# A change to a kernel

A Trainium2 kernel in raw Bass. Each change is traced through the code before it is run; then its result is given, and at the end why.

## The inputs

From the reference program:

~~~python
kernel_name = 'mk_adaln_d1_jaxref_r4_884b7f'
~~~

The reference program's inputs, by name, type and shape:

~~~text
L0_attn_x: float32 [2, 1024, 512]
L0_attn_Wq: float32 [512, 2048]
L0_attn_Wk: float32 [512, 512]
L0_attn_Wv: float32 [512, 512]
L0_attn_Wo: float32 [2048, 512]
L0_ffn_w_gate_up: float32 [4096, 512]
L0_ffn_w_proj: float32 [512, 2048]
L0_c: float32 [2, 512]
L0_wmod: float32 [512, 3072]
~~~

## The kernel

This version passes the check below. Parts that the changes do not touch are left out, as marked.

~~~python
from contextlib import ExitStack
import concourse.bass as bass
import numpy as np
from concourse import mybir
ALU = mybir.AluOpType
ACT = mybir.ActivationFunctionType
AX = mybir.AxisListType
F32 = mybir.dt.float32
F32R = mybir.dt.float32r
BF16 = mybir.dt.bfloat16
P = 128
B, S, E = 2, 1024, 512
T = B * S
H, KVH, D = 32, 8, 64
GQ = H // KVH
HID = 4 * E
QG = 64
CT = E // P
NCH = T // 512
ST = S // P
# ... lines 21 to 34 left out
    def __init__(self, eng, sem, base=0):
        self.eng, self.sem, self.base, self.n = eng, sem, base, 0
# ... lines 37 to 51 left out
def prologue(nc, x, c, wmod, ident_in, gates_dram, ident, modT, hT_hi, hT_lo, prefetch):
    with ExitStack() as ctx:
        sb = lambda n, s, d: ctx.enter_context(nc.sbuf_tensor(n, s, d))
        sem = lambda n: ctx.enter_context(nc.semaphore(n))
# ... lines 56 to 69 left out
        ps = ctx.enter_context(nc.psum_tensor("ps_a", [P, 8, 512], F32))
# ... lines 71 to 75 left out
        gate_in = sem("a_gate_in")
        silu_done, c_turned, cs_ready = sem("a_silu"), sem("a_cT"), sem("a_cs")
        mod_done, gates_mm, modT_done, gates_done, gates_out = (
            sem("a_mod"), sem("a_gmm"), sem("a_modT"), sem("a_gates"), sem("a_gout"))
        graw_copied = sem("a_graw")
        link_dve, var_ready, sqrt_done = sem("a_link"), sem("a_var"), sem("a_sqrt")
        xn_ready, tr_done, h_ready, split_done = sem("a_xn"), sem("a_tr"), sem("a_h"), sem("a_split")
        block = ctx.enter_context(nc.Block())
        def modulate(act, n):
            b = n * B // NCH
            cols = slice(512 * n, 512 * n + 512)
            if n == 0:
                act.wait_ge(modT_done, 2)
            for k in range(CT):
# ... lines 90 to 95 left out
                act.activation(hT_hi[:, k, cols], h, ACT.Identity, bias=bias, scale=scale).then_inc(h_ready, 1)
        @block.sync
        def _(sp):
            sp.dma_start(c_rows[:], c.rearrange("b (k p) -> (b k) p", p=P)).then_inc(c_in, 16)
            sp.dma_start(ident[:], ident_in).then_inc(id_in, 16)
# ... lines 101 to 117 left out
            for v in range(2):
                for n in range(NCH):
                    sp.dma_start(gates_dram[v, n:n + 1, :], graw[n * B // NCH:n * B // NCH + 1, v, :]).then_inc(gates_out, 16)
            sp.wait_ge(gates_out, 16 * 2 * NCH)
# ... lines 122 to 132 left out
        def _(dve):
# ... lines 134 to 153 left out
            def split(n):
                cols = slice(512 * n, 512 * n + 512)
# ... lines 156 to 165 left out
            dve.tensor_copy(cs[:], ps[:, C_BANK, 0:B * CT]).then_inc(cs_ready, 1)
# ... lines 167 to 181 left out
            dve.tensor_copy(graw[:], ps[0:B, 6:8, :]).then_inc(graw_copied, 1)
# ... lines 183 to 186 left out
            dve.scalar_tensor_tensor(out=graw[:], in0=graw[:], scalar=0.25, in1=gsgn[:], op0=ALU.max,
                                     op1=ALU.mult).then_inc(gates_done, 1)
        @block.tensor
        def _(pe):
# ... lines 191 to 215 left out
            pe.transpose(ps[:, C_BANK, 0:B * CT], cs_rows[:], ident[0:B * CT, 0:B * CT]).then_inc(c_turned, 1)
# ... lines 217 to 228 left out
BIG = [7, 6, 5, 4]
TILES = [(p, i, j) for p in range(4) for i in (BIG[p], 7 - BIG[p]) for j in range(i + 1)]
NT = len(TILES)
PAIRS = 8
LAG = 2
P_RING = 3
S_BANK, T_BANK, O_BANK, X_BANK = 0, 4, 6, 7
ROWS = [(0, 0), (0, 1), (0, 2), (0, 3), (1, 0), (1, 1), (1, 2), (1, 3)]
# ... lines 237 to 247 left out
DEN_COLS = 32
# ... lines 249 to 253 left out
class Events:
    def __init__(self, sem, amounts, here):
        self.sem, self.per = sem, sum(amounts)
        self.upto = [sum(amounts[:n + 1]) for n in range(len(amounts))]
        self.early = self.per - sum(amounts[:here]) if here is not None else 0
    def await_(self, eng, g, n):
        n, more = n % len(self.upto), n // len(self.upto)
        value = g * self.per + (self.upto[n] + self.early + more * self.per)
        if not (isinstance(value, int) and value <= 0):
            eng.wait_ge(self.sem, value)
WN = GQ * D + 2 * D
def load_weights(sp, wq, wk, wv, w_raw, w_in, g):
    for w, at, n in ((wq, 0, GQ * D), (wk, GQ * D, D), (wv, GQ * D + D, D)):
        src = w.rearrange("(k p) (g n) -> g p k n", p=P, g=KVH)
        sp.dma_start(w_raw[:, :, at:at + n], src[bass.ds(g, 1)].rearrange("g p k n -> (g p) k n")).then_inc(w_in, 16)
def attention(nc, wq, wk, wv, w_gu, w_p, consts_in, w_in, w_raw, cos, sin, mask, ident, hT_hi, hT_lo, ot_dram, rden_dram,
              tern_gu, tern_p):
    with ExitStack() as ctx:
        sb = lambda n, s, d: ctx.enter_context(nc.sbuf_tensor(n, s, d))
        sem = lambda n: ctx.enter_context(nc.semaphore("b_" + n))
# ... lines 274 to 280 left out
        q_hl = sb("q_hl", [P, GQ, S], F32R)
        k_hh = sb("k_hh", [P, B, S], F32R)
        k_l0 = sb("k_l0", [P, B, S], F32R)
        v_hl = sb("v_hl", [P, B, ST, P], F32R)
        p_32 = sb("p_32", [P, 2, GQ, 9 * P], F32)
        p_hi = sb("p_hi", [P, P_RING, 512], F32R)
# ... lines 287 to 293 stand in the diff
        rd_turned = sb("rd_turned", [P, 2, DEN_COLS], F32)
        wf = sb("wf", [P, UW], F32)
        w_abs = sb("w_abs", [P, UW], BF16)
# ... lines 297 to 300 left out
        above = sb("above", [P, NG], F32)
        ps = ctx.enter_context(nc.psum_tensor("ps_b", [P, 8, 512], F32))
        consts_ready, pads_ready, k_scaled, whi_ready, w_ready = [sem(n) for n in (
# ... lines 304 to 317 stand in the diff
        rows_s = Events(s_ready, [1] * RB, RB - ROWS_BEFORE)
# ... lines 319 to 326 stand in the diff
        V = [n for n, x in enumerate(X_USES) if x[0] == "v"]
        V_HERE = len([n for n in V if n < X_HERE])
        kv_vt, kv_lo = [Events(s, [1] * len(KV), KV_HERE) for s in (vt_ready, k_ready)]
        kv_hi = Events(khi_ready, [2] * len(KV), KV_HERE)
        v_high = Events(vhi_ready, [1] * len(V), V_HERE)
# ... lines 332 to 335 left out
        buf_swap = [Events(swapped[i], [32 if X_USES[n][0] == "kv" else 64 for n in BUF[i]], BUF_HERE[i]) for i in range(2)]
        buf_sum = [Events(rotated[i], [1] * len(BUF[i]), BUF_HERE[i]) for i in range(2)]
        q_high = [Events(qhi_ready[i], [1] * len(QBUF[i]), QBUF_HERE[i]) for i in range(2)]
# ... lines 339 to 345 stand in the diff
                                                   dif_ready, mag_ready, tern_ready)]
        splits_in = Events(w_in, [48], 0)
        splits_scaled, splits_hi, splits_lo = [Events(s, [1], 0) for s in (k_scaled, whi_ready, w_ready)]
        half = [slice(0, D), slice(D, P)]
        class Body:
# ... lines 351 to 354 left out
            def rows(self, T, delay):
                out = []
                for r in range(RB):
                    at = r // 8 * 9 + ROW_AT[r % 8] + delay
                    ranges = (-1, KVH - 2) if r // 8 == PAIRS - 1 else (0, KVH - 1)
# ... lines 360 to 377 left out
            def pairs(self, T, delay):
                return [(self.g - back if back else self.g, n) for n in range(PAIRS) for back in range(2)
                        if 9 * n + delay - STEPS * back == T and self.holds(back, 0, KVH - 1)]
# ... lines 381 to 383 left out
            def blocks(self, T, delay):
                out = []
                for n in range(2 * PAIRS):
                    end = 9 * (n // 2) + (8 if n % 2 else BIG[n // 2 % 4])
                    for back in range(2):
                        if end + delay - STEPS * back == T and self.holds(back, 0, KVH - 1):
                            out.append((self.g - back if back else self.g, n))
                return out
# ... lines 392 to 405 left out
        def tile_of(T):
            p, i, j = TILES[T % NT]
            big = i == BIG[p]
            return T // NT, p % 2, i, j, (j if big else BIG[p] + 1 + j), 2 * (T // 9) + (0 if big else 1)
        def row_of(r):
            pair, k = divmod(r, 8)
# ... lines 412 to 425 left out
        def unit_of(g, u, gu, down):
            if u < 4:
                return gu[bass.ds(g, 1), u].rearrange("g p d -> (g p) d")
            return down[bass.ds(g, 1), u - 4].rearrange("g p r h -> (g p) r h")
# ... lines 430 to 433 left out
            return q[:, 0:4:3, :] if kind == "qx" else q[:, 1:3, :]
        def kv_cols(part):
            return slice(part * 512, part * 512 + 512)
# ... lines 437 to 442 stand in the diff
                blocks_o.await_(sp, g, n)
                sp.dma_start(o_low[:, n % 2, :], o_sb[D:P, n % 2, :]).then_inc(o_shifted[n % 2], 16)
            def store(g, n):
                pair, small = divmod(n, 2)
# ... lines 447 to 453 stand in the diff
                uses_done.await_(sp, g, n)
                for i in range(2 if kind == "kv" else 4):
                    sp.dma_start(rot_x[32 * i:32 * i + 32, buf, :],
                                 rot_s[32 * (i ^ 1):32 * (i ^ 1) + 32, buf, :]).then_inc(swapped[buf], 16)
            def place(g, n):
                kind, unit, hp, _ = X_USES[n]
                buf = buf_of(n)
                q_low[buf].await_(sp, g, QBUF[buf].index(n))
                for h in range(2):
                    for at, src in ((half[0], rot_s), (half[1], rot_x)):
# ... lines 464 to 478 stand in the diff
                sp.dma_start(to, unit_tile(u, w_hat)).then_inc(tern_out, 16)
            def step(body, T):
                for g, n in body.blocks(T, LAG + 1):
                    shift(g, n)
                for g, n, _ in body.uses(T, 5, kinds=("kv", "qx", "qy")):
# ... lines 484 to 498 stand in the diff
                    sp.wait_ge(w_ready, body.g + 1)
                    load_weights(sp, wq, wk, wv, w_raw, w_in, body.g + 1)
# ... lines 501 to 506 stand in the diff
            pe.wait_ge(consts_ready, 2)
            pe.wait_ge(pads_ready, 2)
            def await_x(g, n):
# ... lines 510 to 512 left out
            def project(g, n, k):
# ... lines 514 to 518 left out
                at = GQ * D if kind == "kv" else part * P
                w = slice(at, at + P)
# ... lines 521 to 560 left out
            def turn(g, T):
                unit, parity, i, j, column, block_ = tile_of(T)
# ... lines 563 to 569 left out
            def values(g, T):
                unit, parity, i, j, column, block_ = tile_of(T)
# ... lines 572 to 574 left out
                if j == 0:
                    blocks_o.await_(pe, g, block_ - 1)
# ... lines 577 to 595 left out
        def _(act):
            gu_g = w_gu.rearrange("(g u p) d -> g u p d", g=KVH, p=P)
            wp_g = w_p.rearrange("(u r p) (g h) -> g u p r h", u=2, p=P, g=KVH)
            act.wait_ge(consts_in, 48)
            act.copy(ident_r[:], ident[:]).then_inc(consts_ready, 1)
# ... lines 601 to 605 left out
            def copy_out(g, n):
                pair, small = divmod(n, 2)
                tiles_pv.await_(act, g, 9 * pair + (8 if small else BIG[pair % 4]))
                blocks_out[n % 2].await_(act, g, n // 2 - 1)
                act.copy(o_sb[:, n % 2, :], ps[:, O_BANK, :]).then_inc(o_copied, 1)
            def exponentials(g, r):
                unit, parity, i, h, column, k = row_of(r)
                rows_m.await_(act, g, r)
# ... lines 614 to 620 stand in the diff
                    k_cols = w_raw[:, :, GQ * D:GQ * D + D]
                    act.activation(k_cols, k_cols, ACT.Copy, scale=D ** -0.5).then_inc(k_scaled, 1)
                    splits_scaled.await_(act, body.g, 0)
# ... lines 624 to 627 left out
                for g, n in body.blocks(T, LAG):
                    copy_out(g, n)
                for g, r in body.rows(T, 1):
                    exponentials(g, r)
                for g, n, _ in body.uses(T, 4, kinds=("kv",)):
# ... lines 633 to 635 left out
                    act.copy(rot_c[D:P, buf, :], ps[D:P, X_BANK, :]).then_inc(vt_ready, 1)
                for g, n, _ in body.uses(T, 1, kinds=("v",)):
# ... lines 638 to 640 left out
                    act.copy(v_hl[:, unit, :, 0:D],
                             ps[:, X_BANK, :].rearrange("p (t d) -> p t d", d=D)).then_inc(vhi_ready, 1)
                for g, n, _ in body.uses(T, 8, kinds=("kv",)):
# ... lines 644 to 646 left out
                    for rows in half:
                        act.copy(k_hh[rows, unit, kv_cols(part)], rot_c[0:D, part, :]).then_inc(khi_ready, 1)
# ... lines 649 to 662 left out
        def _(dve):
# ... lines 664 to 675 left out
            def rotary_products(g, n):
# ... lines 677 to 679 left out
                rows = D if kind == "kv" else P
                if kind == "kv":
                    out = [r[0:rows, buf, :] for r in (rot_c, rot_s)]
                    src = ps[0:rows, X_BANK, :]
                    by = [t[0:rows, kv_cols(part)] for t in (cos, sin)]
                else:
                    out = [r[:, buf, :].rearrange("p (q c) -> p q c", q=2) for r in (rot_c, rot_s)]
                    src = ps[:, X_BANK, :].rearrange("p (q c) -> p q c", q=2)
                    by = [quarters(t[:], kind) for t in (cos, sin)]
                dve.tensor_tensor(out[0], src, by[0], ALU.mult)
                dve.tensor_tensor(out[1], src, by[1], ALU.mult).then_inc(x_used, 1)
            def step(body, T):
# ... lines 692 to 694 left out
                for g, r in body.rows(T, 1):
                    maximum(g, r)
                for g, n, _ in body.uses(T, 1, kinds=("v",)):
                    unit = X_USES[n][1]
                    v_high.await_(dve, g, V.index(n))
                    dve.tensor_tensor(v_hl[:, unit, :, D:P], ps[:, X_BANK, :].rearrange("p (t d) -> p t d", d=D),
                                      v_hl[:, unit, :, 0:D].bitcast(F32), ALU.subtract).then_inc(x_used, 1)
                for g, t in body.tile(T, 0):
                    low(g, t)
                for g, n in body.pairs(T, 0):
                    rows_p.await_(dve, g, 8 * n - 1)
# ... lines 706 to 712 stand in the diff
                    dve.tensor_reduce(gsum[:], w_abs[:].rearrange("p (g e) -> p g e", e=QG), AX.X,
                                      ALU.add).then_inc(gsum_ready, 1)
                for g, u in body.units(T, 5):
                    units_sum.await_(dve, g, u)
                    dve.tensor_scalar(gscale[:], gsum[:], 1.0 / QG, 1e-8, ALU.mult, ALU.max).then_inc(gscale_ready, 1)
                for g, u in body.units(T, 6):
                    units_scale.await_(dve, g, u)
                    dve.tensor_scalar(above[:], gscale[:], ROUND_HALF, None, ALU.mult).then_inc(above_ready, 1)
                for g, u in body.units(T, 7):
                    units_above.await_(dve, g, u)
                    units_out.await_(dve, g, u - 1)
                    dve.tensor_tensor(w_hat[:].rearrange("p (g e) -> p g e", e=QG), w_abs[:].rearrange("p (g e) -> p g e", e=QG),
                                      above[:].unsqueeze(2).broadcast_to([P, NG, QG]), ALU.is_gt).then_inc(picked, 1)
# ... lines 726 to 730 left out
        def _(pool):
            pool.memset(k_l0[D:P, :, :].bitcast(F32), 0.0).then_inc(pads_ready, 1)
            pool.wait_ge(pads_ready, 1)
            pool.memset(rd[:], 1.0).then_inc(pads_ready, 1)
            def step(body, T):
                for g, n in body.blocks(T, LAG + 3):
# ... lines 737 to 746 stand in the diff
                    pool.tensor_tensor(rot_c[0:rows, buf, :], rot_c[0:rows, buf, :], rot_x[0:rows, buf, :],
                                       ALU.add).then_inc(rotated[buf], 1)
                for g, n, _ in body.uses(T, 8, kinds=("kv",)):
                    _, unit, part, _ = X_USES[n]
                    kv_hi.await_(pool, g, KV.index(n))
                    pool.tensor_tensor(k_l0[0:D, unit, kv_cols(part)], rot_c[0:D, part, :],
                                       k_hh[0:D, unit, kv_cols(part)].bitcast(F32), ALU.subtract).then_inc(k_ready, 1)
# ... lines 754 to 759 left out
                for g, u in body.units(T, 8):
                    units_picked.await_(pool, g, u)
                    hat = w_hat[:].rearrange("p (g e) -> p g e", e=QG)
                    pool.tensor_tensor(hat, hat, gscale[:].unsqueeze(2).broadcast_to([P, NG, QG]), ALU.mult).then_inc(hat_ready, 1)
# ... lines 764 to 769 left out
                for g, u in body.units(T, 11):
                    units_mag.await_(pool, g, u)
                    units_sign.await_(pool, g, u)
                    pool.tensor_tensor(w_hat[:], w_hat[:], w_sign[:], ALU.mult).then_inc(tern_ready, 1)
            bodies(pool, step)
KT = H * D // P
MT = HID // P
HALF = 256
HT = HALF // P
PIECE = 4
PH = KT // PIECE
NPC = 2 * PH
RING = 2
O_RING = 4
# ... lines 784 to 796 stand in the diff
        free = sb("free", [P, 1], F32)
        w_tern = sb("w_tern_c", [P, 2, 1024], BF16)
        ident_b = sb("ident_b", [P, P], BF16)
        ps = ctx.enter_context(nc.psum_tensor("ps_c", [P, 2, HT, 512], F32))
        ps_t = ctx.enter_context(nc.psum_tensor("ps_t", [P, 2, 1024], BF16))
        wo_hi_ready, wo_ready, ohi_ready, olo_ready, piece_done, y_used, x2_ready = [sem("c_" + n) for n in (
            "wo_hi", "wo", "ohi", "olo", "piece_done", "y_used", "x2_ready")]
# ... lines 804 to 809 stand in the diff
            body(0, True)
            with eng.Fori(1, NCH) as n:
                body(n, False)
        @block.sync
        def _(sp):
            def load_wo(i):
                sp.dma_start(wo_raw[:, i % 2], wo[2 * i * P:2 * (i + 1) * P, :].rearrange("(k p) n -> p k n", p=P)).then_inc(wo_in[i % 2], 16)
# ... lines 817 to 822 stand in the diff
            def load_piece(n, s):
# ... lines 824 to 829 stand in the diff
                    dst = w_tern[:, u % 2].rearrange("p (r d) -> p r d", r=2)
                else:
                    src = wp_n[bass.ds(n, 1), :, u - GU_TERNS, :].rearrange("n p h -> (n p) h")
                    dst = w_tern[:, u % 2]
                sp.dma_start(dst, src).then_inc(tern_in[u % 2], 16)
            def body(n, first):
                for s in range(NPC):
                    i, p = divmod(s, PH)
                    if not (first and s < O_RING):
                        sp.wait_ge(olo_ready, n * NPC + (s + 1 - O_RING))
                    load_piece(n, s)
                    if s in TERN_AT:
                        u = TERN_AT.index(s)
                        if not (first and u < 2):
                            sp.wait_ge(turned, n * TERNS + (u - 1))
                        load_tern(n, u)
                    if first and s < PH - 1:
                        for j in (2 * s + 2, 2 * s + 3):
                            sp.wait_ge(wo_ready, j - 1)
                            load_wo(j)
                    if s == NPC - 1 or (s == PH - 1 and not first):
                        store(n, 0 if s > PH else 1)
            def store(n, i):
                n_ = n if i == 0 else n - 1
                sp.wait_ge(x2_ready, 2 * n + (1 if i == 0 else 0))
                sp.dma_start(x2_n[bass.ds(n_, 1), :, i].rearrange("n p t e -> (n p) t e"), x2[:, i]).then_inc(x2_out[i], 16)
            chunks(sp, body)
            store(NCH, 1)
            for i in range(2):
                sp.wait_ge(x2_out[i], 16 * (NCH + i))
        @block.tensor
        def _(pe):
            def body(n, first):
                for s in range(NPC):
                    i, p = divmod(s, PH)
                    if first and i == 0:
                        pe.wait_ge(wo_ready, 2 * (p + 1))
                    pe.wait_ge(olo_ready, n * NPC + (s + 1))
                    if p == 0 and not first:
                        pe.wait_ge(y_used, 2 * n + (i - 1))
                    for t in range(HT):
                        for k in range(PIECE):
                            hi = o_hi[:, s % RING, k, t * P:(t + 1) * P]
                            lo = o_lo[:, s % RING, k, t * P:(t + 1) * P]
                            kk = p * PIECE + k
                            pe.matmul(ps[:, i, t, :], hi, wo_hi[:, kk, :], start=(kk == 0), stop=False)
                            pe.matmul(ps[:, i, t, :], hi, wo_lo[:, kk, :], start=False, stop=False)
                            ins = pe.matmul(ps[:, i, t, :], lo, wo_hi[:, kk, :], start=False, stop=(kk == KT - 1))
                    ins.then_inc(piece_done, 1)
                    if s - TURN_LAG in TERN_AT:
                        turn(n, first, TERN_AT.index(s - TURN_LAG))
            def turn(n, first, unit):
# ... lines 882 to 888 left out
            chunks(pe, body)
        @block.scalar
        def _(act):
            act.copy(ident_b[:], ident[:]).then_inc(id_ready, 1)
            def output_weights(i):
                act.wait_ge(wo_in[i % 2], 16 * (i // 2 + 1))
                act.copy(wo_hi[:, 2 * i:2 * i + 2, :], wo_raw[:, i % 2]).then_inc(wo_hi_ready, 1)
            def body(n, first):
                for s in range(NPC):
# ... lines 898 to 904 stand in the diff
                    if s - COPY_LAG in TERN_AT:
                        copy_turned(n, TERN_AT.index(s - COPY_LAG))
                    if s % PH == 1:
                        load_rows(n, first, s // PH)
            x_n = x.rearrange("(n i t p) e -> n p i t e", n=NCH, i=2, p=P)
            def load_rows(n, first, i):
                if not first:
                    act.wait_ge(x2_ready, 2 * n + (i - 1))
                act.dma_start(ga[:, i], gates_dram[0, bass.ds(n, 1), :].broadcast_to([P, E])).then_inc(ga_in[i], 16)
                act.dma_start(xt[:, i], x_n[bass.ds(n, 1), :, i].rearrange("n p t e -> (n p) t e")).then_inc(x_in[i], 16)
            def copy_turned(n, unit):
                act.wait_ge(turned, n * TERNS + (unit + 1))
                if unit < GU_TERNS:
                    dst = gu_b.rearrange("p (n v r h c) -> p n v r h c", n=NCH, v=2, r=2, h=2)
                    dst = dst[:, bass.ds(n, 1), unit % 2, :, unit // 2].rearrange("p n r c -> p (n r) c")
                    src = ps_t[:, unit % 2, :].rearrange("p (r c) -> p r c", r=2)
                else:
                    j0 = (unit - GU_TERNS) * 8
                    dst = wp_b.rearrange("p (m n c) -> p n m c", m=MT, n=NCH)
                    dst = dst[:, bass.ds(n, 1), j0:j0 + 8, :].rearrange("p n m c -> p (n m) c")
                    src = ps_t[:, unit % 2, :].rearrange("p (m c) -> p m c", m=8)
                act.copy(dst, src).then_inc(tern_out, 1)
            chunks(act, body)
# ... lines 928 to 933 stand in the diff
                dve.wait_ge(wo_hi_ready, i + 1)
                dve.tensor_tensor(wo_lo[:, 2 * i:2 * i + 2, :], wo_raw[:, i % 2], wo_hi[:, 2 * i:2 * i + 2, :].bitcast(F32),
                                  ALU.subtract).then_inc(wo_ready, 1)
            def add_residual(n, first, i):
# ... lines 938 to 942 left out
                dve.wait_ge(piece_done, n_ * NPC + (i + 1) * PH)
                dve.tensor_tensor(x2[:, i], ps[:, i], ga[:, i].unsqueeze(1).broadcast_to([P, HT, E]), ALU.mult).then_inc(y_used, 1)
                dve.wait_ge(y_used, 2 * n_ + (i + 1))
                dve.tensor_tensor(x2[:, i], x2[:, i], xt[:, i], ALU.add).then_inc(x2_ready, 1)
            def body(n, first):
                for s in range(NPC):
                    if first and s < PH:
                        output_weights(2 * s)
                        output_weights(2 * s + 1)
                    dve.wait_ge(ohi_ready, n * NPC + (s + 1))
                    dve.tensor_tensor(o_lo[:, s % RING], o_raw[:, s % O_RING], o_hi[:, s % RING].bitcast(F32),
                                      ALU.subtract).then_inc(olo_ready, 1)
                    if s == PH:
                        add_residual(n, first, 0)
                    elif s == 0 and not first:
                        add_residual(n, False, 1)
# ... lines 959 to 961 left out
def feed_forward(nc, x2_dram, gates_dram, out, ident, modT, gu_bf, wp_bf, gu_f, wp_f):
    with ExitStack() as ctx:
        sb = lambda n, s, d: ctx.enter_context(nc.sbuf_tensor(n, s, d))
        sem = lambda n: ctx.enter_context(nc.semaphore(n))
        gu = gu_f.rearrange("p (m h k c) -> p m h k c", m=MT, h=2, k=CT)
        wp = wp_f.rearrange("p (m e) -> p m e", m=MT)
        gu_b = gu_bf.rearrange("p (m h k c) -> p m h k c", m=MT, h=2, k=CT)
        wp_b = wp_bf.rearrange("p (m e) -> p m e", m=MT)
# ... lines 970 to 992 left out
        ps = ctx.enter_context(nc.psum_tensor("ps_d", [P, 8, 512], F32))
        Y_BANK, G_BANK = 0, 4
        (gu_saved, wp_saved, gu_ready, wp_ready, gb_in, link_ln, link_rms, var_ready, sqrt_done, xn_ready, tr_done, h32_ready,
         h_split, h_ready, gate_ready, up_ready, sg_ready, a_ready, ahi_ready, alo_ready, used, sq_ready, ssq_ready,
         ssq_turned, rms_ready, rms_sqrt, mod_spread, mod_picked, y_used, out_ready, out_done, one_ready) = [
             sem("d_" + n) for n in (
# ... lines 999 to 1001 left out
        x2_in = [sem("d_x2_in0"), sem("d_x2_in1")]
        block = ctx.enter_context(nc.Block())
        def chunks(eng, body):
            body(0, 0, True, False)
            with eng.Fori(0, (NCH - 2) // 2) as i:
                body(2 * i + 1, 1, False, False)
                body(2 * i + 2, 0, False, False)
            body(NCH - 1, (NCH - 1) % 2, False, True)
# ... lines 1010 to 1012 left out
        def _(sp):
            x2_n = x2_dram.rearrange("(n t p) e -> n p t e", n=NCH, p=P)
            out_n = out.rearrange("(n t p) e -> n p t e", n=NCH, p=P)
            def load_x2(n, parity):
                sp.dma_start(x2[:, parity], x2_n[bass.ds(n, 1)].rearrange("n p t e -> (n p) t e")).then_inc(x2_in[parity], 16)
            def load_gb(n):
                sp.dma_start(gb[:], gates_dram[1, bass.ds(n, 1), :].broadcast_to([P, E])).then_inc(gb_in, 16)
            def store(n):
                sp.wait_ge(out_ready, n)
                sp.dma_start(out_n[bass.ds(n - 1, 1)].rearrange("n p t e -> (n p) t e"), y[:]).then_inc(out_done, 16)
            def body(n, parity, first, last):
                if not first:
                    store(n)
                if not last:
                    load_x2(n + 1, 1 - parity)
                load_gb(n)
# ... lines 1029 to 1031 left out
            sp.wait_ge(out_done, 16 * (NCH + 1))
        @block.tensor
        def _(pe):
            def down(n, first, m):
# ... lines 1036 to 1038 left out
                for t in range(4):
                    if m == 0 and not first:
                        pe.wait_ge(y_used, 4 * n + (t - 3))
                    cols = slice(t * P, (t + 1) * P)
# ... lines 1043 to 1059 left out
            def body(n, parity, first, last):
                for m in range(MT):
                    bank = G_BANK + 2 * (m % 2)
                    if m == PREP_AT and not last:
                        turn_rows(n + 1, True)
                    if m in (PREP_AT, PREP_AT + 1) and not last:
                        pe.wait_ge(h32_ready, (n + 1) * CT + 2 * (m - PREP_AT + 1))
                    if first:
                        pe.wait_ge(gu_ready, m + 1)
                    if m == 1 and not first:
                        pe.wait_ge(rms_ready, n)
                    elif not (first and m < 2):
                        pe.wait_ge(a_ready, n * MT + (m - 1))
                    for half, ready in ((0, gate_ready), (1, up_ready)):
                        for k in range(CT):
                            if m == 0 and half == 0:
                                pe.wait_ge(h_ready, CT * n + (k + 1))
                            pe.matmul(ps[:, bank + half, :], gu[:, m, half, k, :], h_hi[:, parity, k, :], start=(k == 0), stop=False)
                            i = pe.matmul(ps[:, bank + half, :], gu[:, m, half, k, :], h_lo[:, parity, k, :], start=False, stop=(k == CT - 1))
                        i.then_inc(ready, 1)
                    if m:
                        down(n, first, m - 1)
                    elif not first:
                        sum_squares(n)
                down(n, first, MT - 1)
# ... lines 1085 to 1098 left out
        def _(act):
# ... lines 1100 to 1102 left out
            def weights(m):
                if m == 0:
                    act.copy(gu_last[:], gu_b[:, MT - 1]).then_inc(gu_saved, 1)
# ... lines 1106 to 1109 left out
                act.copy(gu[:, m], gu_last[:] if m == MT - 1 else gu_b[:, m]).then_inc(gu_ready, 1)
# ... lines 1111 to 1114 left out
            def body(n, parity, first, last):
                for m in range(MT):
                    if m == 1 and not first:
                        rms_root(n)
                    if m == PREP_AT - 1 and not last:
                        ln_root(act, n + 1)
                    if m == PREP_AT and not last:
                        modulate(act, n + 1)
                    if first and m + 2 < MT:
                        weights(m + 2)
                    act.wait_ge(gate_ready, n * MT + (m + 1))
                    if not (first and m < 2):
                        act.wait_ge(a_ready, n * MT + (m - 1))
                    act.activation(sg[:, m % 2, :], ps[:, G_BANK + 2 * (m % 2), :], ACT.Silu).then_inc(sg_ready, 1)
                    act.wait_ge(a_ready, n * MT + (m + 1))
                    if not (first and m < 2):
                        act.wait_ge(used, n * MT + (m - 1))
                    act.copy(a_hi[:, m % 2, :], a_32[:, m % 2, :]).then_inc(ahi_ready, 1)
# ... lines 1133 to 1135 left out
        def _(pool):
            pool.memset(ones[:], 1.0).then_inc(one_ready, 1)
            pool.memset(free[:], 0.0).then_inc(out_done, 16)
            def body(n, parity, first, last):
                for m in range(MT):
                    pool.wait_ge(a_ready, n * MT + (m + 1))
                    if m == 0:
                        if not first:
                            pool.wait_ge(ssq_turned, n)
                        pool.tensor_tensor(ssq[:], a_32[:, 0, :], a_32[:, 0, :], ALU.mult).then_inc(ssq_ready, 1)
                    else:
                        pool.wait_ge(ssq_ready, n * MT + m)
                        pool.tensor_tensor(sq[:], a_32[:, m % 2, :], a_32[:, m % 2, :], ALU.mult).then_inc(sq_ready, 1)
                        pool.wait_ge(sq_ready, n * (MT - 1) + m)
                        pool.tensor_tensor(ssq[:], ssq[:], sq[:], ALU.add).then_inc(ssq_ready, 1)
            chunks(pool, body)
        @block.vector
        def _(dve):
            LN_LINKS, RMS_LINKS = 8 + 5, 5
            def statistics(n, parity, first):
                chain = Chain(dve, link_ln, n * LN_LINKS)
                dve.wait_ge(x2_in[parity], loads(n, parity))
# ... lines 1158 to 1162 left out
                dve.tensor_copy(modc[:].unsqueeze(1), mod_n[:, bass.ds(n, 1)]).then_inc(mod_picked, 1)
# ... lines 1164 to 1173 left out
            def split(n, parity, k):
                dve.wait_ge(h32_ready, n * CT + (k + 1))
                dve.tensor_copy(h_hi[:, parity, k, :], xn[:, k, :]).then_inc(h_split, 1)
                dve.wait_ge(h_split, n * CT + (k + 1))
                dve.tensor_tensor(h_lo[:, parity, k, :], xn[:, k, :], h_hi[:, parity, k, :].bitcast(F32), ALU.subtract).then_inc(h_ready, 1)
            def finish(n, between):
                dve.wait_ge(ssq_turned, n)
                dve.tensor_scalar(var[:, 1], ps[:, G_BANK + 2, 0:4], 1.0 / HID, RMS_EPS, ALU.mult, ALU.add).then_inc(rms_ready, 1)
# ... lines 1182 to 1187 left out
                for t in range(4):
                    dve.scalar_tensor_tensor(out=y[:, t, :], in0=ps[:, Y_BANK + t, :], scalar=rstd[:, 1, t:t + 1],
                                             in1=gb[:], op0=ALU.mult, op1=ALU.mult).then_inc(y_used, 1)
            def add_residual(n, parity):
                dve.wait_ge(y_used, 4 * n)
                dve.tensor_tensor(y[:], y[:], x2[:, parity], ALU.add).then_inc(out_ready, 1)
            def weights(m):
                if m == 0:
                    dve.tensor_copy(wp_last[:], wp_b[:, MT - 1]).then_inc(wp_saved, 1)
# ... lines 1197 to 1200 left out
                dve.tensor_copy(wp[:, m], wp_last[:] if m == MT - 1 else wp_b[:, m]).then_inc(wp_ready, 1)
            def body(n, parity, first, last):
                def low(m):
                    dve.wait_ge(ahi_ready, n * MT + (m + 1))
                    dve.tensor_tensor(a_lo[:, m % 2, :], a_32[:, m % 2, :], a_hi[:, m % 2, :].bitcast(F32),
                                      ALU.subtract).then_inc(alo_ready, 1)
                for m in range(MT):
                    if first:
                        weights(m)
                    if m > 1 or (m == 1 and first):
                        low(m - 1)
                    dve.wait_ge(sg_ready, n * MT + (m + 1))
                    dve.wait_ge(up_ready, n * MT + (m + 1))
                    if not (first and m < 2):
                        dve.wait_ge(ssq_ready, n * MT + (m - 1))
                    dve.tensor_tensor(a_32[:, m % 2, :], ps[:, G_BANK + 2 * (m % 2) + 1, :], sg[:, m % 2, :],
                                      ALU.mult).then_inc(a_ready, 1)
                    if m == 0 and not first:
                        finish(n, lambda: low(0))
                    if m == 1 and not first:
                        add_residual(n, 1 - parity)
                    if m == PREP_AT - 3 and not last:
                        statistics(n + 1, 1 - parity, False)
                    if m == PREP_AT - 2 and not last:
                        normalise(n + 1, 1 - parity)
                    if PREP_AT <= m < PREP_AT + CT and not last:
                        split(n + 1, 1 - parity, m - PREP_AT)
                low(MT - 1)
            for n in range(NCH):
                i = dve.tensor_copy(mod_n[:, n], modT[:, 2:4, :, n * B // NCH])
# ... lines 1231 to 1236 left out
            chunks(dve, body)
            finish(NCH, lambda: None)
            add_residual(NCH, (NCH - 1) % 2)
def transformer_block(nc, x, wq, wk, wv, wo, w_gu, w_p, c, wmod, cos_in, sin_in, mask_in, ident_in, out):
    rows = x.rearrange("b s e -> (b s) e")
    out_rows = out.rearrange("b s e -> (b s) e")
    dram = lambda n, s, d: nc.dram_tensor(n, s, d).ap()
# ... lines 1244 to 1250 stand in the diff
    x2_dram = dram("residual", (D + T, E), F32)[D:, :]
    with ExitStack() as outer:
        ident = outer.enter_context(nc.sbuf_tensor("ident", [P, P], F32))
        modT = outer.enter_context(nc.sbuf_tensor("modT", [P, 4, CT, B], F32))
        with ExitStack() as ctx:
# ... lines 1256 to 1262 left out
            def prefetch(sp):
                load_weights(sp, wq, wk, wv, w_raw, w_in, 0)
                for dst, src in ((cos, cos_in), (sin, sin_in), (mask, mask_in)):
                    sp.dma_start(dst[:], src).then_inc(consts_in, 16)
            prologue(nc, rows, c, wmod, ident_in, gates_dram, ident, modT, hT_hi, hT_lo, prefetch)
            attention(nc, wq, wk, wv, w_gu, w_p, consts_in, w_in, w_raw, cos, sin, mask, ident, hT_hi, hT_lo, ot_dram,
                      rden_dram, tern_gu, tern_p)
        with ExitStack() as ctx:
            sb = lambda n, s, d: ctx.enter_context(nc.sbuf_tensor(n, s, d))
            wo_lo = sb("wo_lo", [P, KT, E], F32R)
            gu_b = sb("gu_b", [P, CT * 2 * HID], BF16)
# ... lines 1274 to 1280 stand in the diff
        feed_forward(nc, x2_dram, gates_dram, out_rows, ident, modT, gu_b, wp_b, gu, wp)
INPUTS = ["L0_attn_x", "L0_attn_Wq", "L0_attn_Wk", "L0_attn_Wv", "L0_attn_Wo", "L0_ffn_w_gate_up", "L0_ffn_w_proj",
          "L0_c", "L0_wmod"]
def kernel(**inputs):
# ... lines 1285 to 1294 left out
    out = nc.dram_tensor("out", (B, S, E), F32, kind="ExternalOutput").ap()
# ... lines 1296 to 1298 left out
~~~

## The check

Each version is built for the chip and then run in the instruction-level simulator with its race detector on. The run must end, and the outputs must be finite and agree with the reference within bounds. A version can fail by a data race, a semaphore race, a deadlock, NaN or inf, wrong values, a read of memory that it has not written, or a refusal by the build. The simulator fills memory that was never written with NaN and refuses most reads of bytes that still belong to an earlier tile. The race detector takes semaphore waits and drains, with what follows from them, as order. Queue order serves between TensorE's matmuls and transposes, except in the row-tile case below; on another engine it does not order a compute instruction's write after an earlier compute instruction's read, whatever the distance. It also counts as data races, when nothing orders them, two engines on one PSUM bank and 32-partition quadrant, reads included; two matmuls from different row tiles of one tiling mode into one bank and quadrant; and two Pool instructions in which different Q7 cores both read or both write the same 16 partitions, the cores being counted from each operand's start partition. A wait on an engine's compute instruction covers its earlier compute instructions. Most reads of SBUF or PSUM bytes last written under another tensor's name are refused, padding included.

## Change 1, to the kernel above

~~~diff
--- before.py
+++ after.py
@@ -287,7 +287,6 @@
         p_lo = sb("p_lo", [P, P_RING, 512], F32R)
         o_sb = sb("o_sb", [P, 2, 512], F32)
         o_low = sb("o_low", [D, 2, 512], F32)
-        rd_all = sb("rd_all", [D, 512], F32)
         negm = sb("negm", [P, len(ROWS)], F32)
         den = sb("den", [P, 2, len(ROWS)], F32)
         rd = sb("rd_b", [P, 2, DEN_COLS], F32)
@@ -304,14 +303,14 @@
             "consts_ready", "pads_ready", "k_scaled", "whi_ready", "w_ready")]
         s_ready, max_ready, p_ready, t_ready, phi_ready, plo_ready, pv_done = [sem(n) for n in (
             "s_ready", "max_ready", "p_ready", "t_ready", "phi_ready", "plo_ready", "pv_done")]
-        o_copied, o_added, o_scaled = sem("o_copied"), sem("o_added"), sem("o_scaled")
+        o_copied, o_added = sem("o_copied"), sem("o_added")
         o_shifted, o_out = [[sem("%s%d" % (n, i)) for i in range(2)] for n in ("o_shifted", "o_out")]
         x_ready, x_used, vt_ready, khi_ready, k_ready, vhi_ready = [sem(n) for n in (
             "x_ready", "x_used", "vt_ready", "khi_ready", "k_ready", "vhi_ready")]
         swapped, rotated, qhi_ready, qlo_ready, q_placed = [[sem("%s%d" % (n, i)) for i in range(2)] for n in (
             "swapped", "rotated", "qhi_ready", "qlo_ready", "q_placed")]
-        rd_ready, rd_flipped, rd_out = [sem(n) for n in ("rd_ready", "rd_flipped", "rd_out")]
-        rd_in = [sem("rd_in%d" % i) for i in range(2)]
+        rd_ready, rd_flipped = sem("rd_ready"), sem("rd_flipped")
+        rd_out = [sem("rd_out%d" % i) for i in range(2)]
         wf_in, abs_ready, sign_ready, gsum_ready, gscale_ready, above_ready, picked, hat_ready, dif_ready, mag_ready, tern_ready, tern_out = [
             sem("t_" + n) for n in ("in", "abs", "sign", "gsum", "gscale", "above", "picked", "hat", "dif", "mag", "tern", "out")]
         block = ctx.enter_context(nc.Block())
@@ -319,8 +318,8 @@
         rows_m = Events(max_ready, [1] * RB, RB - ROWS_BEFORE)
         rows_p = Events(p_ready, [1] * RB, RB - ROWS_BEFORE)
         tiles_t, tiles_hi, tiles_lo, tiles_pv = [Events(s, [1] * STEPS, None) for s in (t_ready, phi_ready, plo_ready, pv_done)]
-        blocks_o, blocks_a, blocks_s = [Events(s, [1] * (2 * PAIRS), None) for s in (o_copied, o_added, o_scaled)]
-        blocks_shift, blocks_rd, blocks_out = [[Events(s, [16] * PAIRS, None) for s in pair] for pair in (o_shifted, rd_in, o_out)]
+        blocks_o, blocks_a = [Events(s, [1] * (2 * PAIRS), None) for s in (o_copied, o_added)]
+        blocks_shift, blocks_out = [[Events(s, [16] * PAIRS, None) for s in pair] for pair in (o_shifted, o_out)]
         uses_x, uses_done = [Events(s, [1] * X_BODY, X_HERE) for s in (x_ready, x_used)]
         KV = [n for n, x in enumerate(X_USES) if x[0] == "kv"]
         KV_HERE = len([n for n in KV if n < X_HERE])
@@ -339,7 +338,7 @@
         q_low = [Events(qlo_ready[i], [1] * len(QBUF[i]), QBUF_HERE[i]) for i in range(2)]
         q_place = [Events(q_placed[i], [64] * len(QBUF[i]), QBUF_HERE[i]) for i in range(2)]
         pairs_rd, pairs_flip = [Events(s, [1] * PAIRS, None) for s in (rd_ready, rd_flipped)]
-        pairs_out = Events(rd_out, [64] * PAIRS, None)
+        pairs_out = [Events(s, [64] * (PAIRS // 2), None) for s in rd_out]
         units_in, units_out = [Events(s, [16] * UNITS, None) for s in (wf_in, tern_out)]
         units_abs, units_sign, units_sum, units_scale, units_above, units_picked, units_hat, units_dif, units_mag, units_tern = [
             Events(s, [1] * UNITS, None) for s in (abs_ready, sign_ready, gsum_ready, gscale_ready, above_ready, picked, hat_ready,
@@ -437,6 +436,7 @@
         @block.sync
         def _(sp):
             ot_g = ot_dram.rearrange("(g h d) t -> g d h t", g=KVH, h=GQ)
+            rden_g = rden_dram.rearrange("(g h) (u i q) -> g u i h q", u=B, g=KVH, q=P)
             tern_gu_g = tern_gu.rearrange("(g u p) d -> g u p d", g=KVH, p=P)
             tern_p_g = tern_p.rearrange("(u r p) (g h) -> g u p r h", u=2, p=P, g=KVH)
             def shift(g, n):
@@ -447,7 +447,7 @@
                 i = 7 - BIG[pair % 4] if small else BIG[pair % 4]
                 cols = slice(pair // 4 * S + i * P, pair // 4 * S + i * P + P)
                 to = ot_g[bass.ds(g, 1), :, :, cols].rearrange("g d h t -> (g d) h t")
-                blocks_s.await_(sp, g, n)
+                blocks_a.await_(sp, g, n)
                 sp.dma_start(to, o_sb[0:D, n % 2, :].rearrange("d (h t) -> d h t", h=GQ)).then_inc(o_out[n % 2], 16)
             def swap(g, n):
                 kind, buf = X_USES[n][0], buf_of(n)
@@ -464,15 +464,13 @@
                         sp.dma_start(as_f32(quarters(q_hl[at, 2 * hp + h, :], kind)),
                                      src[half[h], buf, :].rearrange("p (q c) -> p q c", q=2)).then_inc(q_placed[buf], 16)
             def save_den(g, n):
+                big = BIG[n % 4]
                 pairs_flip.await_(sp, g, n)
                 for b in range(P // DEN_COLS):
-                    rows = slice(DEN_COLS * b, DEN_COLS * b + DEN_COLS)
-                    sp.dma_start(rden_dram[n % 2, :, rows], rd_turned[rows.start:rows.start + len(ROWS), n % 2, :]).then_inc(rd_out, 16)
-            def spread_den(g, n):
-                if n % 2 == 0:
-                    pairs_out.await_(sp, g, n // 2)
-                row = rden_dram[n // 2 % 2, GQ * (n % 2):GQ * (n % 2) + GQ, :].rearrange("(o h) q -> o (h q)", o=1)
-                sp.dma_start(rd_all[:], row.broadcast_to([D, GQ * P])).then_inc(rd_in[n % 2], 16)
+                    cols = slice(DEN_COLS * b, DEN_COLS * b + DEN_COLS)
+                    to = rden_g[bass.ds(g, 1), n // 4, 7 - big:big + 1:2 * big - 7, :, cols]
+                    sp.dma_start(to.rearrange("g i h q -> (g i) h q"),
+                                 rd_turned[cols.start:cols.start + len(ROWS), n % 2, :]).then_inc(rd_out[n % 2], 16)
             def store_unit(g, u):
                 to = unit_of(g, u, tern_gu_g, tern_p_g)
                 units_tern.await_(sp, g, u)
@@ -484,15 +482,10 @@
                     swap(g, n)
                 for g, n, _ in body.uses(T, 10, kinds=("qx", "qy")):
                     place(g, n)
-                for g, n in body.blocks(T, LAG + 5):
+                for g, n in body.blocks(T, LAG + 4):
                     store(g, n)
                 for g, n in body.pairs(T, 2):
                     save_den(g, n)
-                for g, n in body.pairs(T, 6):
-                    spread_den(g, 2 * n)
-                for g, n in body.blocks(T, LAG + 5):
-                    if n % 2 == 0:
-                        spread_den(g, n + 1)
                 for g, u in body.units(T, 12):
                     store_unit(g, u)
                 if T == W_LOAD and body.holds(0, 0, KVH - 2):
@@ -501,6 +494,7 @@
             bodies(sp, step)
             for n in range(2):
                 sp.wait_ge(o_out[n], 16 * PAIRS * KVH)
+                sp.wait_ge(rd_out[n], 64 * PAIRS // 2 * KVH)
             sp.wait_ge(tern_out, 16 * UNITS * KVH)
         @block.tensor
         def _(pe):
@@ -614,7 +608,7 @@
                 nk = (i + 1) * P
                 s = ps[:, S_BANK:S_BANK + 4, :].rearrange("p b c -> p (b c)")[:, ROW_BANK[k] * 512:ROW_BANK[k] * 512 + nk]
                 act.activation(p_32[:, parity, h, column * P:column * P + nk], s, ACT.Exp, bias=negm[:, k:k + 1], scale=1.0,
-                               accum_out=den[:, parity, k:k + 1]).then_inc(p_ready, 1)
+                               accum_out=den[:, parity, (k + GQ) % 8:(k + GQ) % 8 + 1]).then_inc(p_ready, 1)
             def step(body, T):
                 if body.split(T, W_HIGH):
                     splits_in.await_(act, body.g, 0)
@@ -706,7 +700,7 @@
                     dve.reciprocal(rd[:, n % 2, 0:len(ROWS)], den[:, n % 2, :]).then_inc(rd_ready, 1)
                 for g, n in body.pairs(T, 1):
                     pairs_rd.await_(dve, g, n)
-                    pairs_out.await_(dve, g, n - 2)
+                    pairs_out[n % 2].await_(dve, g, n // 2 - 1)
                     dve.transpose(rd_turned[:, n % 2, :], rd[:, n % 2, :]).then_inc(rd_flipped, 1)
                 for g, u in body.units(T, 4):
                     units_abs.await_(dve, g, u)
@@ -737,10 +731,6 @@
                     blocks_shift[n % 2].await_(pool, g, n // 2)
                     pool.tensor_tensor(o_sb[0:D, n % 2, :], o_sb[0:D, n % 2, :], o_low[:, n % 2, :],
                                        ALU.add).then_inc(o_added, 1)
-                for g, n in body.blocks(T, LAG + 4):
-                    blocks_a.await_(pool, g, n)
-                    blocks_rd[n % 2].await_(pool, g, n // 2)
-                    pool.tensor_tensor(o_sb[0:D, n % 2, :], o_sb[0:D, n % 2, :], rd_all[:], ALU.mult).then_inc(o_scaled, 1)
                 for g, n, _ in body.uses(T, 6, kinds=("kv", "qx", "qy")):
                     rows, buf = D if X_USES[n][0] == "kv" else P, buf_of(n)
                     buf_swap[buf].await_(pool, g, BUF[buf].index(n))
@@ -784,13 +774,14 @@
 TERN_AT = (0, 1, 2, 3, 4, 5)
 TURN_LAG, COPY_LAG = 1, 2
 TERNS, GU_TERNS = 6, 4
-def project_outputs(nc, x, wo, tern_gu, tern_p, ot_dram, gates_dram, x2_dram, ident, wo_lo, o_hi, o_lo, gu_b, wp_b):
+def project_outputs(nc, x, wo, tern_gu, tern_p, ot_dram, rden_dram, gates_dram, x2_dram, ident, wo_lo, o_hi, o_lo, gu_b, wp_b):
     with ExitStack() as ctx:
         sb = lambda n, s, d: ctx.enter_context(nc.sbuf_tensor(n, s, d))
         sem = lambda n: ctx.enter_context(nc.semaphore(n))
         wo_raw = sb("wo_raw", [P, 2, 2, E], F32)
         wo_hi = sb("wo_hi", [P, KT, E], F32R)
         o_raw = sb("o_raw", [P, O_RING, PIECE, HALF], F32)
+        o_by = sb("o_by", [P, O_RING, PIECE, HALF], F32)
         ga = sb("ga", [P, 2, E], F32)
         xt = sb("xt_c", [P, 2, HT, E], F32)
         x2 = sb("x2_c", [P, 2, HT, E], F32)
@@ -804,6 +795,8 @@
         wo_in, tern_in, ga_in, x_in, x2_out = [[sem("c_%s%d" % (n, i)) for i in range(2)] for n in (
             "wo_in", "tern_in", "ga_in", "x_in", "x2_out")]
         o_in = [sem("c_o_in%d" % i) for i in range(O_RING)]
+        by_in = [sem("c_by_in%d" % i) for i in range(O_RING)]
+        o_divided = sem("c_o_divided")
         turned, tern_out, id_ready = [sem("c_" + n) for n in ("turned", "tern_out", "id")]
         block = ctx.enter_context(nc.Block())
         def chunks(eng, body):
@@ -817,6 +810,7 @@
             load_wo(0)
             load_wo(1)
             ot_n = ot_dram.rearrange("(k p) (n i t) -> n p i k t", p=P, n=NCH, i=2)
+            by_n = rden_dram.rearrange("(k o) (n i t) -> n i o k t", n=NCH, i=2, o=2)
             x2_n = x2_dram.rearrange("(n i t p) e -> n p i t e", n=NCH, i=2, p=P)
             gu_n = tern_gu.rearrange("(h n v r p) d -> n p h v r d", h=2, n=NCH, v=2, p=P)
             wp_n = tern_p.rearrange("(n p) (j h) -> n p j h", p=P, j=2)
@@ -824,6 +818,9 @@
                 i, p = divmod(s, PH)
                 k = slice(p * PIECE, (p + 1) * PIECE)
                 sp.dma_start(o_raw[:, s % O_RING], ot_n[bass.ds(n, 1), :, i, k].rearrange("n p k t -> (n p) k t")).then_inc(o_in[s % O_RING], 16)
+                for o in range(2):
+                    src = by_n[bass.ds(n, 1), i, o, k].broadcast_to([D, PIECE, HALF])
+                    sp.dma_start(o_by[D * o:D * o + D, s % O_RING], src).then_inc(by_in[s % O_RING], 16)
             def load_tern(n, u):
                 if u < GU_TERNS:
                     src = gu_n[bass.ds(n, 1), :, u // 2, u % 2].rearrange("n p r d -> (n p) r d")
@@ -898,7 +895,7 @@
                     if first and s < PH:
                         output_weights(2 * s)
                         output_weights(2 * s + 1)
-                    act.wait_ge(o_in[s % O_RING], n * (16 * NPC // O_RING) + 16 * (s // O_RING + 1))
+                    act.wait_ge(o_divided, n * NPC + (s + 1))
                     if not (first and s < RING):
                         act.wait_ge(piece_done, n * NPC + (s + 1 - RING))
                     act.copy(o_hi[:, s % RING], o_raw[:, s % O_RING]).then_inc(ohi_ready, 1)
@@ -928,6 +925,13 @@
         @block.gpsimd
         def _(pool):
             pool.memset(free[:], 0.0).then_inc(x2_out[1], 16)
+            def body(n, first):
+                for s in range(NPC):
+                    slot, turn = s % O_RING, s // O_RING + 1
+                    pool.wait_ge(o_in[slot], n * (16 * NPC // O_RING) + 16 * turn)
+                    pool.wait_ge(by_in[slot], n * (32 * NPC // O_RING) + 32 * turn)
+                    pool.tensor_tensor(o_raw[:, slot], o_raw[:, slot], o_by[:, slot], ALU.mult).then_inc(o_divided, 1)
+            chunks(pool, body)
         @block.vector
         def _(dve):
             def output_weights(i):
@@ -1244,7 +1248,7 @@
     gates_dram = dram("gates", (2, NCH, E), F32)
     attention_out = dram("attention_out", (P + H * D, T), F32)
     ot_dram = attention_out[P:, :]
-    rden_dram = dram("reciprocals", (2, len(ROWS), P), F32)
+    rden_dram = dram("reciprocals", (ST + H, T), F32)[ST:, :]
     ternary = dram("ternary", (P + 2 * HID, E), BF16)
     tern_gu = ternary[P:, :]
     tern_p = dram("ternary_down", (P + E, HID), BF16)[P:, :]
@@ -1274,7 +1278,7 @@
             o_hi = sb("o_hi", [P, RING, PIECE, HALF], F32R)
             o_lo = sb("o_lo", [P, RING, PIECE, HALF], F32R)
             wp_b = sb("wp_b", [P, MT * E], BF16)
-            project_outputs(nc, rows, wo, tern_gu, tern_p, ot_dram, gates_dram, x2_dram, ident,
+            project_outputs(nc, rows, wo, tern_gu, tern_p, ot_dram, rden_dram, gates_dram, x2_dram, ident,
                             wo_lo, o_hi, o_lo, gu_b, wp_b)
         gu = outer.enter_context(nc.sbuf_tensor("gu", [P, CT * 2 * HID], F32R))
         wp = outer.enter_context(nc.sbuf_tensor("wp", [P, MT * E], F32R))
~~~

### Trace

1. Hunks in order.
- `rd_all` is removed.
- Semaphores `o_scaled`, `rd_in` and the single `rd_out` go; `rd_out` becomes a pair.
- Events `blocks_s` and `blocks_rd` go; `pairs_out` becomes two lists of four amounts of 64.
- `rden_g` is a new DRAM view.
- `store` waits `blocks_a`.
- `save_den` writes final DRAM places, and `spread_den` is gone.
- `store` moves from LAG+5 to LAG+4.
- sp gets a tail wait on `rd_out`.
- `accum_out` column becomes `(k + GQ) % 8`.
- The DVE transpose waits `pairs_out[n % 2]`.
- The Pool scaling is removed.
- `project_outputs` gets `rden_dram`, `o_by`, `by_in[4]`, `o_divided`, the view `by_n`, two broadcast loads per piece, an Act wait on `o_divided`, and a Pool loop that multiplies.
- `rden_dram` becomes (8+32, 2048) with its first 8 rows cut off.

2. Do the removed names have readers left? `blocks_s` was read in `store`, `blocks_rd` in the Pool scaling, `rd_all` there and in `spread_den`. Each printed use is changed or gone.

3. `o_sb` and `o_low` after the scaling is removed. For block n: `copy_out` writes `o_sb` after `blocks_out[n % 2].await_(act, g, n // 2 - 1)`. `shift` waits `blocks_o`. Pool waits `blocks_shift` and adds, incrementing `o_added`. `store` waits `blocks_a` and reads `o_sb[0:D]`. Is the overwrite by block n+2 ordered after every reader of n? Its `copy_out` waits for store n, which followed add n, which followed shift n. The next `shift` write of `o_low` follows `o_copied` of n+2, hence add n too. The two semaphores per parity see no increment of n+2 before the waits on n are met. Closed by the `blocks_out` wait.

4. Can the move to LAG+4 deadlock? The add is Pool's at LAG+3, and its shift is sp's at LAG+1. Pool also waits on swaps issued by sp at use delay 5, consumed at delay 6. So sp at step T needs Pool at T-1, which needs sp at T-2. No cycle. Last block: end 71, plus LAG+4 = 77, minus 72 gives step 5 of the following body with `back` = 1, handled by `body.blocks` as LAG+5 was.

5. `rd_turned` reuse. `pairs_out[i]` has per = 256, upto 64, 128, 192, 256, early 0. Pair 0: index -1 gives g*256 + 256 - 256 = g*256, nothing needed at g=0. Pair 2: index 0, g*256+64, the four DMAs of pair 0. Pair 6: index 2, g*256+192. Pair 1 is like pair 0 on the other semaphore. At g=1 pair 0 waits 256, all four even pairs. Increments of pair n+2 come only after the transpose that waited for n, so full counts identify DMAs; 64 means four DMAs of 16. This satisfies the Trainium skill's DMA page, which wants one semaphore per in-flight slot. No other increment can satisfy it.

6. `rd` itself: is reciprocal n+2 written over a transpose n still reading? Both are Vector instructions, and queue order does not count. Transpose n+1 waits `pairs_rd` for reciprocal n+1, which comes after transpose n in the queue (steps 9n+9 against 9n+1), and that wait covers earlier ones. Ordered.

7. Column mapping. The old `spread_den` took rows `GQ * (n % 2)`, so k 0..3 was the big row block and 4..7 the small one. Now k=0 goes to column 4 and k=4 to column 0: small first. The 32x32 block transpose gives `rd_turned[32b + c, r] = rd[32b + r, c]`, so partitions 32b..32b+7 hold eight rows for q = 32b..32b+31. The target slice `7 - big:big + 1:2 * big - 7`: big 7 is 0:8:7 → {0, 7}; 6 is 1:7:5 → {1, 6}; 5 is 2:6:3 → {2, 5}; 4 is 3:5:1 → {3, 4}. Small comes first, and h runs inside it. It matches. `n // 4` is the batch, as `pair // 4 * S` is in `store`.

8. Shapes of that DMA: the target is [2, 4, 32], the source [8, 32]; both have 256 elements in the same flat order. Could the builder refuse unequal ranks? The target's i and h steps (128*(2*big-7) and 2048) cannot merge into one dimension, so the two sides stay different. The source moves partitions only through dim 0, which obeys the partition rule, and the three-dimensional side is DRAM. The Trainium skill does not say that DMA sides need equal shapes; it describes the generator looking at each side's slowest dimension separately (8 and 2 here). No printed line settles the builder's check, so this remains a risk, not a finding. The stepped slice form is also used by `q[:, 0:4:3, :]`.

9. Completion into the next phase. Each `rd_out[n]` gets 64 * 4 pairs * 8 groups = 2048. The tail wait is 64 * 8 // 2 * 8 = 2048. All reciprocals land before sp leaves the block. Coverage: 8 groups x 8 pairs x 2 blocks x 4 heads x 128 = 65536 = 32 * 2048, so every element is written once before it is read, under the same tensor name.

10. The reading view. `by_n` is "(k o) (n i t)": n=4, i=2, t=256, o=2, k=16. `o_raw` partition p of chunk k is row 128k+p, which is head 2k + p//64. `o_by[D * o:D * o + D]` takes row 2k+o. Heads are g*4+h in both arrays. Tokens are n*512 + i*256 + t in both. The source [1, 4, 256] broadcasts to [64, 4, 256], equal to the destination; a repeating source is allowed.

11. Pool loop counts: KT=16, PH=4, NPC=8, O_RING=4. n=0, s=0: slot 0, turn 1, waits o_in 16 and by_in 32. s=4: 32 and 64. n=1, s=0: 32+16=48 and 64+32=96. n=3, s=7: slot 3, 96+32=128 and 192+64=256. Issued per slot: 8 loads give 128 and 256. The counts agree.

12. Slot reuse: sp waits `olo_ready` n*8 + s+1-4 before both loads. That value means DVE read `o_raw` of s-4, after `ohi_ready`, after Act waited `o_divided`, after Pool finished reading `o_by` and writing `o_raw`. Both tensors are free, and two loads on a `by_in` never overlap the next turn's. Act's direct `o_in` wait vanished, but `o_divided` n*8+s+1 implies it. DVE's `o_raw` read follows `ohi_ready`, hence the Pool write.

13. Pool operands: SBUF fp32, [128, 4, 256], in place, start partition 0, so each core keeps its own 16 partitions; successive instructions use different slots. Same-slot instructions four apart are separated by the DMA waits. The Pool loop waits only on loads, which wait on `olo_ready` of four pieces back; no cycle.

14. Space: phase c adds 16 KiB. Inner: 8+32+16+16+4+8+8+4+0.25, about 96.3 KiB. Outer: 32+32+8+8+16 plus about 0.6, about 96.6 KiB. The total is near 193 KiB against about 208 usable. It fits. `gu` and `wp` are allocated after the inner stack closes, so their placement does not move. There is a handful more semaphores.

15. Values: dividing after the fp32 store and before the hi/lo split is the same product, finite, since sums of exponentials are at least 1.

16. Weighing: waits, counts and mapping close. The riskiest new access is the `save_den` DMA into DRAM and its later broadcast read, closed by `sp.wait_ge(rd_out[n], 64 * PAIRS // 2 * KVH)`. The remaining doubt is the unequal ranks in step 8. The forecast is that the version passes.

Verdict before the run: it passes the check (chance of passing: 84 in 100).

### Result

The version passed the check. It also gave the right result on a Trainium2 chip.

## Why change 1 passed

A near version failed with a semaphore race:

~~~text
SemaphoreRace: DVE (I-7215) waits for semaphore $161 b_rd_out >= 64, which can be met by SP (I-547) (incremented it to 16), SP (I-548) (incremented it to 32), SP (I-549) (incremented it to 48), SP (I-550) (incremented it to 64) and also by SP (I-563) (incremented it to 80), SP (I-564) (incremented it to 96), SP (I-565) (incremented it to 112), SP (I-566) (incremented it to 128): on hardware the wait may pass after either.
~~~

From that version to this one (the hunks that bear on the fault; 5 others are left out):

~~~diff
--- before.py
+++ after.py
@@ -310,5 +310,6 @@
         swapped, rotated, qhi_ready, qlo_ready, q_placed = [[sem("%s%d" % (n, i)) for i in range(2)] for n in (
             "swapped", "rotated", "qhi_ready", "qlo_ready", "q_placed")]
-        rd_ready, rd_flipped, rd_out = [sem(n) for n in ("rd_ready", "rd_flipped", "rd_out")]
+        rd_ready, rd_flipped = sem("rd_ready"), sem("rd_flipped")
+        rd_out = [sem("rd_out%d" % i) for i in range(2)]
         wf_in, abs_ready, sign_ready, gsum_ready, gscale_ready, above_ready, picked, hat_ready, dif_ready, mag_ready, tern_ready, tern_out = [
             sem("t_" + n) for n in ("in", "abs", "sign", "gsum", "gscale", "above", "picked", "hat", "dif", "mag", "tern", "out")]
@@ -338,5 +339,5 @@
         q_place = [Events(q_placed[i], [64] * len(QBUF[i]), QBUF_HERE[i]) for i in range(2)]
         pairs_rd, pairs_flip = [Events(s, [1] * PAIRS, None) for s in (rd_ready, rd_flipped)]
-        pairs_out = Events(rd_out, [64] * PAIRS, None)
+        pairs_out = [Events(s, [64] * (PAIRS // 2), None) for s in rd_out]
         units_in, units_out = [Events(s, [16] * UNITS, None) for s in (wf_in, tern_out)]
         units_abs, units_sign, units_sum, units_scale, units_above, units_picked, units_hat, units_dif, units_mag, units_tern = [
@@ -470,5 +471,5 @@
                     to = rden_g[bass.ds(g, 1), n // 4, 7 - big:big + 1:2 * big - 7, :, cols]
                     sp.dma_start(to.rearrange("g i h q -> (g i) h q"),
-                                 rd_turned[cols.start:cols.start + len(ROWS), n % 2, :]).then_inc(rd_out, 16)
+                                 rd_turned[cols.start:cols.start + len(ROWS), n % 2, :]).then_inc(rd_out[n % 2], 16)
             def store_unit(g, u):
                 to = unit_of(g, u, tern_gu_g, tern_p_g)
@@ -494,5 +495,5 @@
             for n in range(2):
                 sp.wait_ge(o_out[n], 16 * PAIRS * KVH)
-            sp.wait_ge(rd_out, 64 * PAIRS * KVH)
+                sp.wait_ge(rd_out[n], 64 * PAIRS // 2 * KVH)
             sp.wait_ge(tern_out, 16 * UNITS * KVH)
         @block.tensor
@@ -700,5 +701,5 @@
                 for g, n in body.pairs(T, 1):
                     pairs_rd.await_(dve, g, n)
-                    pairs_out.await_(dve, g, n - 2)
+                    pairs_out[n % 2].await_(dve, g, n // 2 - 1)
                     dve.transpose(rd_turned[:, n % 2, :], rd[:, n % 2, :]).then_inc(rd_flipped, 1)
                 for g, u in body.units(T, 4):
~~~

The weak place is the reuse of `rd_turned[:, n % 2, :]`. `save_den` stores each pair by four DMAs of 16, and `transpose` n+2 must wait for those of pair n. Here `pairs_out[n % 2].await_(dve, g, n // 2 - 1)` waits on one semaphore per parity. Pair n+2 adds to it only after its transpose, which waited for pair n, so 64 (g = 0, pair 2) can mean only pair 0's four DMAs.

The near version had one `rd_out` and `pairs_out.await_(dve, g, n - 2)`. Its message names I-547 to I-550, likely pair 0's stores, and I-563 to I-566, likely pair 1's. Both sets may be in flight, so 64 could mix them while a store of pair 0 still reads the slot.

The same DVE wait stood in the earlier passing kernel. There `spread_den` ran `pairs_out.await_(sp, g, n // 2)` on the sync queue at `pairs(T, 6)`, before the next pair's `save_den`, so the increments came in order. The change removes that wait, and the split semaphore replaces its protection.

The rule is in the message, and the Trainium skill's DMA page agrees: DMAs of different slots in flight together must not share a semaphore when a wait counts only some of them, as early completions of one fill the count of another; the four of one pair may share, since the wait is for their full total. The chip run gave the right result; the near version on a chip is not run.

The trace in hindsight. Step 5 decided it: "Increments of pair n+2 come only after the transpose that waited for n", with waits of 64, 128 and 192 recounted. The tail, 64 * 4 * 8 = 2048, the slot totals of 128 and 256, and the space near 193 KiB also recount. Step 2 named `rd_all` in `spread_den` but not the wait on `pairs_out` there, the one whose removal makes the split necessary. Step 7 took the row order from the old `spread_den`; part of `row_of`, which sets it, is left out. Step 15's "sums of exponentials are at least 1" rests on `maximum`, which is left out. The pass settles step 8's doubt: the build accepts the [2, 4, 32] target with the [8, 32] source.

To carry over. When a change removes a consumer that waited on a DMA semaphore, check whether that wait also kept later DMAs from incrementing it; if so, alternating slots whose wait counts only some of the DMAs in flight need another wait that keeps that order, or a semaphore each, with every new increment ordered after the wait on the slot's previous use or after the increments which that wait counted.
